# A change to a kernel

A Trainium2 kernel in Tile. Each change is traced through the code before it is run; then its result is given, and at the end why.

## The kernel

This version passes the check below.

~~~python
from contextlib import ExitStack
import concourse.bass as bass
import concourse.tile as tile
from concourse import mybir
from concourse.masks import make_identity
from concourse._compat import with_exitstack
F32 = mybir.dt.float32
BF16 = mybir.dt.bfloat16
FP8 = mybir.dt.float8e3
I32 = mybir.dt.int32
U32 = mybir.dt.uint32
U16 = mybir.dt.uint16
U8 = mybir.dt.uint8
AF = mybir.ActivationFunctionType
ALU = mybir.AluOpType
AX = mybir.AxisListType
P = 128
N_TOK, TOK_D = 32, 300
N_MH, EMB = 20, 64
ROW = EMB + 1
D1, D2, D3 = 1024, 512, 256
TOK_GROUP = 2
TOK_LAG = 3
TOK_BUFS = 6
HOT_BUFS = 2
FETCH_FROM = 4
FETCH_STEPS = 16.5
FETCH_AHEAD = {1: 25.0, 2: 19.5}
COLUMN_AHEAD = 4
COLUMN_LAG = 1
LOADS = 32
ROW_BYTES = 4 * TOK_D
WAKE = 27
EARLY = 3
BLOCK = 256
LAYER_TILES = 3
TWOS, ONES = 12, 8
SLOTS = 2 * LAYER_TILES
FRONT_STEPS = 24
FRONT_PACE = 2.0
TILE_STEPS = 10.4
TILE_STEPS_SUMS = 8.5
TILE_STEPS_LAST = 9.0
STORE_LAG = 2
HALF = P // 2
UPPER = 256.0
COUNT = 64.0
N_SMALL = 3 * N_MH + 4
ONEHOT = 6
SPLIT = 7
PART = 3 * SPLIT
STEPS = -(-HALF // ONEHOT)
TABLE_PACE = 1.5
LAYER_TIME = 2.5
SMALL = ("e1", "o4", "e2", "e3", "o1", "o2", "o3")
WIDE_IN_FRONT = ("mh1", "mh3", "oh2", "oh4")
COLUMN = {f: k * ROW for k, f in enumerate(("e1", "e2", "e3", "o1", "o2", "o3", "o4"))}
TOK_AT = 7 * ROW
WIDE_AT = COLUMN["o4"]
G_COLS = TOK_AT + TOK_D
IDX_MH = N_TOK
IDX_COLS = N_TOK + N_SMALL
@with_exitstack
def kernel_body(
    ctx: ExitStack,
    tc: tile.TileContext,
    idx: bass.AP,
    word: bass.AP,
    mh1: bass.AP,
    mh2: bass.AP,
    mh3: bass.AP,
    oh1: bass.AP,
    oh2: bass.AP,
    oh3: bass.AP,
    oh4: bass.AP,
    w1: bass.AP,
    b1: bass.AP,
    w2: bass.AP,
    b2: bass.AP,
    w3: bass.AP,
    b3: bass.AP,
    wd: bass.AP,
    bd: bass.AP,
    out: bass.AP,
):
    nc = tc.nc
    B = out.shape[0]
    NSUB, N = BLOCK // P, LAYER_TILES * P
    M1, M2, M3 = D1 // P, D2 // P, D3 // P
    tables = {"e1": mh1, "o4": oh4, "e2": mh2, "e3": mh3, "o1": oh1, "o2": oh2, "o3": oh3}
    slices, n_h = {}, 0
    for f in SMALL:
        n = -(-tables[f].shape[0] // P)
        slices[f] = (n_h, n_h + n)
        n_h += n
    tokp = ctx.enter_context(tc.tile_pool(name="tok", bufs=TOK_BUFS))
    const = ctx.enter_context(tc.tile_pool(name="const", bufs=1))
    idxp = ctx.enter_context(tc.tile_pool(name="idx", bufs=4))
    keyp = ctx.enter_context(tc.tile_pool(name="keys", bufs=1))
    scp = ctx.enter_context(tc.tile_pool(name="sc", bufs=2))
    ohp = ctx.enter_context(tc.tile_pool(name="onehot", bufs=HOT_BUFS))
    cp = ctx.enter_context(tc.tile_pool(name="counts", bufs=2))
    fp = ctx.enter_context(tc.tile_pool(name="fetched", bufs=2))
    gp = ctx.enter_context(tc.tile_pool(name="g", bufs=3))
    wp = ctx.enter_context(tc.tile_pool(name="wide", bufs=2))
    xp = ctx.enter_context(tc.tile_pool(name="x", bufs=1))
    hp = ctx.enter_context(tc.tile_pool(name="h", bufs=1))
    ps_h = ctx.enter_context(tc.tile_pool(name="ps_h", bufs=2, space=bass.MemoryType.PSUM))
    ps_c = ctx.enter_context(tc.tile_pool(name="ps_c", bufs=2, space=bass.MemoryType.PSUM))
    ps_g = ctx.enter_context(tc.tile_pool(name="ps_g", bufs=1, space=bass.MemoryType.PSUM))
    ps_v = ctx.enter_context(tc.tile_pool(name="ps_v", bufs=1, space=bass.MemoryType.PSUM))
    chunk_rows = [
        [(0, 300, 428)],
        [(0, 428, 556)],
        [(0, 556, 684)],
        [(1, 684, 748), (1 + EMB, 0, TOK_D - 2 * P)],
        [(0, TOK_D - 2 * P, TOK_D - P)],
        [(0, TOK_D - P, TOK_D)],
    ]
    chunk_k = [max(at + b - a for at, a, b in rows) for rows in chunk_rows]
    chunk_at = [1, 1 + 2 * ROW, 1 + 4 * ROW, WIDE_AT, G_COLS - 2 * P, G_COLS - P]
    NK = len(chunk_rows)
    N_EARLY = 3
    ident = const.tile([P, P], F32, name="ident")
    make_identity(nc, ident)
    ident_bf = const.tile([P, P], BF16, name="ident_bf")
    nc.vector.tensor_copy(ident_bf, ident)
    scale = const.tile([P, NK], F32, name="scale")
    nc.vector.memset(scale, 1.0)
    nc.vector.memset(scale[:, 0:1], 1.0 / N_MH)
    nc.vector.memset(scale[0:EMB, 1:2], 1.0 / N_MH)
    nc.vector.memset(scale[:, 4:6], 1.0 / N_TOK)
    nc.vector.tensor_reduce(scale[:, 3:4], ident[:, 0 : 1 + EMB], AX.X, ALU.add)
    nc.vector.tensor_scalar(
        scale[:, 3:4], scale[:, 3:4], 1.0 - 1.0 / N_TOK, 1.0 / N_TOK, op0=ALU.mult, op1=ALU.add
    )
    own = ps_v.tile([P, 512], F32, name="own")
    tok_sum = own[:, 128 : 128 + TOK_D]
    iota_i = keyp.tile([P, n_h], I32, name="iota_i", tag="low")
    nc.gpsimd.iota(iota_i, pattern=[[1, n_h]], base=0, channel_multiplier=0)
    iota_s = keyp.tile([P, n_h], BF16, name="iota_s", tag="keys")
    nc.vector.tensor_copy(iota_s, iota_i)
    nc.vector.tensor_copy(own[:, 0 : n_h // 2], iota_s.bitcast(F32))
    iota = own[:, 0 : n_h // 2].bitcast(BF16)
    first = const.tile([P, 2, N_SMALL], I32, name="first")
    lookups = [("e1", N_MH), ("e2", N_MH), ("e3", N_MH), ("o1", 1), ("o2", 1), ("o3", 1), ("o4", 1)]
    at = 0
    for f, n in lookups:
        nc.vector.memset(first[:, :, at : at + n], slices[f][0])
        at += n
    terms = const.tile([P, n_h, 3 * ROW], BF16, name="terms")
    minus_count = const.tile([P, P], BF16, name="minus_count")
    nc.vector.tensor_single_scalar(minus_count, ident, -1.0 / COUNT, op=ALU.mult)
    zeros = const.tile([P, ROW], F32, name="zeros")
    nc.vector.memset(zeros, 0.0)
    def load_tables(part0, tag):
        raw = hp.tile([P, PART, ROW], F32, name="raw", tag=tag)
        for f in SMALL:
            table, (h0, h1) = tables[f], slices[f]
            full, rest = divmod(table.shape[0], P)
            a, b = max(h0, part0), min(h0 + full, part0 + PART)
            if a < b:
                nc.sync.dma_start(
                    out=raw[:, a - part0 : b - part0, :],
                    in_=table[(a - h0) * P : (b - h0) * P, :].rearrange("(h p) d -> p h d", p=P),
                )
            if rest and part0 <= h0 + full < part0 + PART:
                nc.sync.dma_start(out=raw[rest:P, h0 + full - part0, :], in_=zeros[rest:P, :])
                nc.sync.dma_start(out=raw[0:rest, h0 + full - part0, :], in_=table[full * P :, :])
        return raw
    def convert_tables():
        tags = ("even", "odd")
        parts = range(0, n_h, PART)
        raws = [load_tables(parts[k], tags[k]) for k in range(2)]
        yield
        pieces = []
        for k, part0 in enumerate(parts):
            for at in range(part0, min(part0 + PART, n_h), SPLIT):
                pieces.append((k, at, min(at + SPLIT, part0 + PART, n_h)))
        def term(p, c):
            _, a, b = pieces[p]
            return terms[:, a:b, c * ROW : (c + 1) * ROW]
        def rows(p):
            k, a, b = pieces[p]
            return raws[k][:, a - parts[k] : b - parts[k], :]
        def make(p, c):
            if c == 0:
                nc.scalar.activation(term(p, 0), rows(p), AF.Copy, scale=COUNT)
                return
            _, a, b = pieces[p]
            left = ps_h.tile([P, SPLIT, ROW], F32, name="left", tag="ph")[:, 0 : b - a, :]
            nc.tensor.matmul(left, ident, rows(p), start=True, stop=False)
            for k in range(c):
                nc.tensor.matmul(left, minus_count, term(p, k), start=False, stop=(k == c - 1))
            nc.scalar.activation(term(p, c), left, AF.Copy, scale=COUNT)
        for step in range(len(pieces) + 2):
            for c in (2, 1, 0):
                if 0 <= step - c < len(pieces):
                    make(step - c, c)
            k, _, b = pieces[min(max(step - 2, 0), len(pieces) - 1)]
            if step >= 2 and b in parts and k + 2 < len(parts):
                raws.append(load_tables(parts[k + 2], tags[k % 2]))
            yield 1
    w1_sb = const.tile([P, NK, D1], F32, name="w1_sb")
    w2_sb = const.tile([P, M1, D2], F32, name="w2_sb")
    w3_sb = const.tile([P, M2, D3], F32, name="w3_sb")
    wd_sb = const.tile([P, M3], F32, name="wd_sb")
    b1_sb = const.tile([P, M1], F32, name="b1_sb")
    b2_sb = const.tile([P, M2], F32, name="b2_sb")
    b3_sb = const.tile([P, M3], F32, name="b3_sb")
    bd_sb = const.tile([1, 1], F32, name="bd_sb")
    def load_weights():
        nc.vector.memset(w1_sb[0:1, 3, :], 0.0)
        for k, rows in enumerate(chunk_rows):
            for at, a, b in rows:
                nc.sync.dma_start(out=w1_sb[at : at + b - a, k, :], in_=w1[a:b, :])
        nc.sync.dma_start(out=w2_sb, in_=w2.rearrange("(k p) m -> p k m", p=P))
        nc.sync.dma_start(out=w3_sb, in_=w3.rearrange("(k p) m -> p k m", p=P))
        for sb, dram in ((wd_sb, wd), (b1_sb, b1), (b2_sb, b2), (b3_sb, b3), (bd_sb, bd)):
            nc.sync.dma_start(out=sb, in_=dram)
    g_of = {}
    def features(t):
        if t not in g_of:
            g_of[t] = gp.tile([P, G_COLS], F32, name="g")
        return g_of[t]
    n_groups = N_TOK // TOK_GROUP
    n_all = B // P * n_groups + TOK_LAG
    summed = set()
    token_indices = {}
    def add_up(t, q, rows):
        a, b = rows
        if q == 0:
            nc.vector.tensor_add(tok_sum, a, b)
        else:
            nc.vector.tensor_add(tok_sum, tok_sum, a)
            to = tok_sum
            if q == n_groups - 1:
                to = features(t)[:, TOK_AT:G_COLS]
                summed.add(t)
            nc.vector.tensor_add(to, tok_sum, b)
    def tokens():
        under_way = []
        for n in range(n_all):
            if n < n_all - TOK_LAG:
                t, q = divmod(n, n_groups)
                it = token_indices[t // NSUB][:, t % NSUB, :].bitcast(U32)
                tok_rows = tokp.tile([P, TOK_GROUP * TOK_D], F32, name="tok_rows")
                rows = []
                for r in range(TOK_GROUP):
                    j = q * TOK_GROUP + r
                    if j == N_TOK - 1 and t in fetched:
                        rows.append(fetched.pop(t))
                        continue
                    rows.append(tok_rows[:, r * TOK_D : (r + 1) * TOK_D])
                    nc.gpsimd.indirect_dma_start(
                        out=rows[-1],
                        out_offset=None,
                        in_=word,
                        in_offset=bass.IndirectOffsetOnAxis(ap=it[:, j : j + 1], axis=0),
                    )
                under_way.append((t, q, rows))
            if n >= TOK_LAG:
                add_up(*under_way.pop(0))
            yield 1
    fetched, columns = {}, {}
    word_bytes = word.bitcast(U8).rearrange("n d -> (n d)").unsqueeze(0)
    def load_column(t):
        columns[t] = fp.tile([1, P], I32, name="column")
        nc.sync.dma_start(
            out=columns[t], in_=idx[t * P : (t + 1) * P, N_TOK - 1 : N_TOK].rearrange("n o -> o n")
        )
    def column_offsets(t):
        column = columns[t]
        low = ROW_BYTES & -ROW_BYTES
        nc.vector.tensor_single_scalar(column, column, ROW_BYTES // low, op=ALU.mult)
        nc.vector.tensor_single_scalar(column, column, low.bit_length() - 1, op=ALU.logical_shift_left)
    def fetch(t):
        rows = fp.tile([P, TOK_D], F32, name="fetched").bitcast(U8)
        column = columns.pop(t)
        for p0 in range(0, P, LOADS):
            _, values = nc.values_load_multi_w_load_instructions(
                column[:, p0 : p0 + LOADS],
                engines=[mybir.EngineType.SP],
                min_val=0,
                max_val=(word.shape[0] - 1) * ROW_BYTES,
                skip_runtime_bounds_check_because="the indices are rows of the table",
            )
            for i, value in enumerate(values):
                p = p0 + i
                nc.sync.dma_start(out=rows[p : p + 1, :], in_=word_bytes[:, bass.ds(value, ROW_BYTES)])
                if p == P - 1:
                    fetched[t] = rows.bitcast(F32)
                yield 1
    def load_indices(blk):
        b0 = blk * BLOCK
        it = idxp.tile([P, NSUB, N_TOK], I32, name="it")
        nc.sync.dma_start(
            out=it, in_=idx[b0 : b0 + BLOCK, 0:N_TOK].rearrange("(s p) c -> p s c", p=P)
        )
        ix = keyp.tile([P, 2, N_SMALL], I32, name="ix")
        nc.sync.dma_start(
            out=ix, in_=idx[b0 : b0 + BLOCK, IDX_MH:IDX_COLS].rearrange("(p f) c -> p f c", f=2)
        )
        token_indices[blk] = it
        return ix
    def lookup_keys(ix):
        low = keyp.tile([P, 2, N_SMALL], I32, name="low", tag="low")
        nc.vector.tensor_single_scalar(low, ix, P - 1, op=ALU.bitwise_and)
        nc.vector.tensor_single_scalar(ix, ix, 7, op=ALU.logical_shift_right)
        keys = keyp.tile([P, 2, 2 * N_SMALL], BF16, name="keys", tag="keys")
        view = keys.rearrange("p w (f c) -> p w f c", f=2)
        nc.vector.tensor_copy(view[:, 0], low)
        nc.vector.tensor_add(view[:, 1], ix, first)
        return keys
    def key_columns(keys):
        two = ps_c.tile([P, 2, 512], F32, name="pc")
        pk = two[:, 0, 0:P].bitcast(BF16).rearrange("p (w c) -> p w c", w=2)
        for w in range(2):
            nc.tensor.transpose(pk[:, w, :], keys[:, w, :], ident_bf)
        sc = scp.tile([P, P, 2, 2], BF16, name="sc")
        def evict():
            nc.vector.tensor_copy(
                sc.rearrange("p c w d -> p w c d"), pk.unsqueeze(3).to_broadcast([P, 2, P, 2])
            )
        return sc, evict
    def one_hots(sc, s, i):
        b = i * ONEHOT
        rows = min(ONEHOT, HALF - b)
        hot = ohp.tile([P, 2 * ONEHOT, n_h], BF16, name="hot")
        shape = [P, 2 * rows, n_h // 2, 2]
        at = s * HALF + b
        nc.vector.tensor_tensor(
            hot[:, 0 : 2 * rows, :].rearrange("p i (n d) -> p i n d", d=2),
            iota.rearrange("p (n d) -> p n d", d=2).unsqueeze(1).to_broadcast(shape),
            sc[:, at : at + rows].rearrange("p b w d -> p (b w) d").unsqueeze(2).to_broadcast(shape),
            ALU.is_equal,
        )
        upper = hot.rearrange("p (k w) n -> p k w n", w=2)[HALF:P, 0:rows, 0, 0:P]
        nc.scalar.activation(upper, upper, AF.Copy, scale=UPPER)
        return hot
    def counts(cnt, hot, i):
        b = i * ONEHOT
        rows = min(ONEHOT, HALF - b)
        n = rows // 2
        pc = ps_c.tile([P, 2, 512], F32, name="pc")
        for k in range(rows):
            at = k % n * n_h
            nc.tensor.matmul(
                pc[:, k // n, at : at + n_h], hot[:, 2 * k, 0:P], hot[:, 2 * k + 1, :], start=True, stop=True
            )
        nc.scalar.activation(
            cnt[:, :, b : b + rows].rearrange("l h (g k) -> l h g k", g=2),
            pc[:, :, 0 : n * n_h].rearrange("l g (k h) -> l h g k", h=n_h),
            AF.Copy,
        )
    def field_columns(g, pair):
        a, b = COLUMN[pair[0]], COLUMN[pair[-1]]
        by_field = g[:, 0:TOK_AT].rearrange("p (f d) -> p f d", d=ROW)
        return by_field[:, a // ROW : b // ROW + 1 : max((b - a) // ROW, 1)]
    def small_sums(t, cnt):
        by_slice = cnt.bitcast(FP8)
        for i in (0, 2, 4, 6):
            pair = SMALL[i : i + 2]
            n = len(pair)
            pg = ps_g.tile([P, 2, 3 * ROW], F32, name="pg")
            def evict(pair=pair, n=n, pg=pg):
                nc.vector.tensor_reduce(
                    field_columns(features(t), pair),
                    pg[:, 0:n, :].rearrange("p f (c d) -> p f d c", c=3),
                    AX.X,
                    ALU.add,
                )
            for j, f in enumerate(pair):
                h0, h1 = slices[f]
                for h in range(h0, h1):
                    nc.tensor.matmul(
                        pg[:, j, :], by_slice[:, h, :], terms[:, h, :], start=(h == h0), stop=(h == h1 - 1)
                    )
                    yield evict if f == pair[-1] and h == h1 - 1 else None
    def wide_term(g):
        wide = wp.tile([P, 1], F32, name="wide")
        nc.vector.tensor_reduce(
            wide,
            g[:, 2 * ROW - 1 : 8 * ROW - 1].rearrange("p (c d) -> p c d", d=2 * ROW)[:, :, 0:2],
            AX.XY,
            ALU.add,
        )
        nc.vector.tensor_add(g[:, WIDE_AT : WIDE_AT + 1], wide, g[:, 0:1])
    x_ring = xp.tile([P, SLOTS, NK, P], F32, name="x")
    class Block:
        def __init__(self, first, n):
            self.first, self.n, self.missing = first, n * P, NK * n
            at = first % SLOTS
            self.x = x_ring[:, at : at + n]
        def transpose(self, t, ks):
            at = t - self.first
            g = features(t)
            n = 3
            banks = len(ks) // n
            if banks > 1:
                two = ps_c.tile([P, 2, 512], F32, name="pc")
            else:
                two = ps_h.tile([P, 1, n * P], F32, name="pt", tag="ph")
            pt = two[:, :, 0 : n * P].rearrange("p a (c b) -> p a c b", c=n)
            for j, k in enumerate(ks):
                c = chunk_at[k]
                nc.tensor.transpose(pt[:, j // n, j % n, :], g[:, c : c + P], ident)
            self.missing -= len(ks)
            def evict():
                nc.vector.tensor_tensor(
                    self.x[:, at, ks[0] : ks[-1] + 1, :].rearrange("p (a c) b -> p a c b", a=banks),
                    pt,
                    scale[:, ks[0] : ks[-1] + 1]
                    .rearrange("p (a c) -> p a c", a=banks)
                    .unsqueeze(3)
                    .to_broadcast([P, banks, n, P]),
                    ALU.mult,
                )
            return evict
        def chunk(self, k):
            return self.x[: chunk_k[k], :, k, :]
        def wide(self):
            return self.x[0:1, :, 3, :]
    def early_part(block):
        part = []
        for pair in range(2):
            two = ps_c.tile([P, 2, 512], F32, name="pc")
            part += [two[:, 0, :], two[:, 1, :]]
        part.append(ps_g.tile([P, 2, 3 * ROW], F32, name="pg").rearrange("p f d -> p (f d)"))
        for m, to in enumerate(part):
            for k in range(N_EARLY):
                nc.tensor.matmul(
                    to[:, 0 : block.n],
                    w1_sb[: chunk_k[k], k, m * P : (m + 1) * P],
                    block.chunk(k)[:, 0],
                    start=(k == 0),
                    stop=False,
                )
        return part
    pending, rows_out, stores = [], [], []
    def flush_rows():
        while rows_out:
            rows_out.pop(0)()
    def flush_stores(all_of_them=False):
        for entry in list(stores):
            entry[0] -= 1
            if all_of_them or entry[0] < 0:
                stores.remove(entry)
                entry[1]()
    def flush_outputs():
        while pending:
            pending.pop(0)()
    def N_of(src):
        return src.shape[-1] * (src.shape[1] if len(src.shape) == 3 else 1)
    def layer(dst, weights, bias, srcs, n_out, part=None):
        n = N_of(srcs[0])
        for m in range(n_out):
            begun = part is not None and m < len(part)
            ph = part[m] if begun else ps_h.tile([P, N], F32, name="ph", tag="ph")
            for k, src in enumerate(srcs):
                if begun and k < N_EARLY:
                    continue
                if k == len(srcs) - 1:
                    flush_outputs()
                to = ph[:, 0:n]
                if len(src.shape) == 3:
                    to = to.rearrange("p (a b) -> p a b", b=P)
                nc.tensor.matmul(
                    to,
                    weights[: src.shape[0], k, m * P : (m + 1) * P],
                    src,
                    start=(k == 0),
                    stop=(k == len(srcs) - 1),
                )
                if k < len(srcs) - 1:
                    yield 1
            def evict(m=m, ph=ph):
                nc.scalar.activation(dst[:, m, 0:n], ph[:, 0:n], AF.Relu, bias=bias[:, m : m + 1])
            pending.append(evict)
            yield 1
    def mlp(block, part=None):
        n = block.n
        flush_rows()
        h1 = hp.tile([P, M1, N], F32, name="h1", tag="odd")
        yield from layer(h1, w1_sb, b1_sb, [block.chunk(k) for k in range(NK)], M1, part)
        h2 = hp.tile([P, M2, N], F32, name="h2", tag="even")
        yield from layer(h2, w2_sb, b2_sb, [h1[:, k, 0:n] for k in range(M1)], M2)
        flush_outputs()
        h3 = hp.tile([P, M3, N], F32, name="h3", tag="odd")
        yield from layer(h3, w3_sb, b3_sb, [h2[:, k, 0:n] for k in range(M2)], M3)
        po = ps_h.tile([1, N], F32, name="po", tag="ph")
        for k in range(M3):
            if k == M3 - 1:
                flush_outputs()
            nc.tensor.matmul(
                po[:, 0:n], wd_sb[:, k : k + 1], h3[:, k, 0:n], start=(k == 0), stop=(k == M3 - 1)
            )
            yield 1
        def finish():
            y = block.wide()
            nc.vector.tensor_add(y, po[:, 0:n].rearrange("o (a b) -> o a b", b=P), y)
            nc.scalar.activation(y, y, AF.Sigmoid, bias=bd_sb)
            b0 = block.first * P
            def store():
                nc.sync.dma_start(out=out[b0 : b0 + n, :].rearrange("(a b) o -> o a b", b=P), in_=y)
            stores.append([STORE_LAG, store])
        rows_out.append(finish)
    class Paced:
        def __init__(self, gen, size=1):
            self.gen, self.size, self.done = gen, size, 0
        def to(self, size):
            while self.done < size:
                work = next(self.gen, self)
                if work is self:
                    return
                self.done += (work or 0) * self.size
        def finish(self):
            for _ in self.gen:
                pass
    n_of = {f: slices[f][1] - slices[f][0] for f in SMALL}
    sizes_of_pairs = [sum(n_of[f] for f in SMALL[i : i + 2]) for i in (0, 2, 4, 6)]
    large = -(-sizes_of_pairs[1] // 6)
    early_sums = {1: sizes_of_pairs[0], 9: sizes_of_pairs[2], **{i: large for i in range(3, 7)}}
    early_sums[7] = sizes_of_pairs[1] - 5 * large
    late_sums = {2: large, 10: sizes_of_pairs[3]}
    sums_done = [0]
    for i in range(STEPS):
        sums_done.append(min(sums_done[-1] + early_sums.get(i, 0) + late_sums.get(i, 0), n_h))
    later = []
    def run_sums(gen, n, step, due):
        for _ in range(n):
            evict = next(gen, None)
            if evict:
                later.append((due, evict))
    def flush(step):
        for entry in [e for e in later if e[0] <= step]:
            later.remove(entry)
            entry[1]()
    tiles = B // P
    n_steps = tiles * STEPS + WAKE
    mlp_work = NK * M1 + M1 * M2 + M2 * M3 + M3
    sizes = [LAYER_TILES] * ((tiles - 2 * TWOS - ONES) // LAYER_TILES) + [2] * TWOS + [1] * ONES
    ends = [n for k, size in enumerate(sizes) for n in [sum(sizes[: k + 1])] * size]
    block_of = {}
    front = FRONT_STEPS * FRONT_PACE
    pace = (n_all - front) / (n_steps - FRONT_STEPS)
    def tokens_by(step):
        return min(FRONT_PACE * step, front + pace * (step - FRONT_STEPS))
    def summed_at(t):
        n = n_groups * (t + 1) + TOK_LAG
        return n / FRONT_PACE if n < front else FRONT_STEPS + (n - front) / pace
    fetches = [(summed_at(t) - FETCH_AHEAD[t % 3], t) for t in range(FETCH_FROM, tiles) if t % 3]
    fetching = []
    def speed(step):
        left = n_steps - step
        return 1 / (TILE_STEPS if left > WAKE else TILE_STEPS_SUMS if left > STEPS + EARLY else TILE_STEPS_LAST)
    def start(block):
        layers = Paced(mlp(block), LAYER_TIME * block.n / P)
        layers.total = mlp_work * layers.size
        return layers
    def block_for(t):
        if t not in block_of:
            n = ends[t] - t
            block = Block(t, n)
            block_of.update({t + k: block for k in range(n)})
        return block_of[t]
    ctx.enter_context(tc.manual_schedule())
    ix = load_indices(0)
    toks = Paced(tokens())
    tables_on_chip = convert_tables()
    next(tables_on_chip)
    tables_on_chip = Paced(tables_on_chip)
    sc, evict = key_columns(lookup_keys(ix))
    evict()
    hot = one_hots(sc, 0, 0)
    layers, cnt, sums, waiting, complete = None, None, None, [], []
    for step in range(n_steps):
        t, i = divmod(step, STEPS)
        s = t % NSUB
        blk = t // NSUB + 1
        more = blk * NSUB < tiles
        if i == 0:
            sums = small_sums(t - 1, cnt) if 1 <= t <= tiles else None
            if t < tiles:
                if s == 0 and t:
                    sc = next_sc
                cnt = cp.tile([P, n_h, HALF], U16, name="cnt", tag="counts")
        if t < tiles:
            hot_now = hot
            if more and s == 0 and i == 0:
                ix = load_indices(blk)
            if more and s == 0 and i == 8:
                next_keys = lookup_keys(ix)
            if i < STEPS - 1:
                hot = one_hots(sc, s, i + 1)
            elif t + 1 < tiles:
                hot = one_hots(next_sc if s == NSUB - 1 else sc, (s + 1) % NSUB, 0)
            flush_outputs()
            counts(cnt, hot_now, i)
            tables_on_chip.to(TABLE_PACE * (step - 2))
            if t == 1 and i == STEPS - 1:
                load_weights()
        else:
            flush_outputs()
        if sums:
            run_sums(sums, early_sums.get(i, 0), step, step)
        outputs = list(rows_out)
        if waiting and step >= waiting[0][0]:
            _, k, ks = waiting[0]
            if k in summed or ks[0] < N_EARLY and k == tiles - 1:
                waiting.pop(0)
                block = block_for(k)
                later.append((step, block.transpose(k, ks)))
                if not block.missing:
                    complete.append(block)
        if complete and layers is None:
            flush(step)
            block = complete.pop(0)
            layers, target = start(block), 0
        for at, t_f in fetches:
            if step == int(at) - COLUMN_AHEAD:
                load_column(t_f)
            if step == int(at) - COLUMN_LAG:
                column_offsets(t_f)
            if step == int(at):
                fetching.append((at, Paced(fetch(t_f))))
        for at, rows in list(fetching):
            rows.to(P * (step + 1 - at) / FETCH_STEPS)
            if step + 1 - at >= FETCH_STEPS:
                rows.finish()
                fetching.remove((at, rows))
        toks.to(tokens_by(step + 1))
        if t < tiles and more and s == 1 and i == (5 if t > 1 else 9):
            next_sc, evict = key_columns(next_keys)
            later.append((step, evict))
        ahead = 0
        if sums:
            ahead = n_h * (i + 1) / STEPS - sums_done[i + 1]
        if layers:
            target += mlp_work * LAYER_TIME * speed(step)
            layers.to(target + ahead)
            if layers.done >= layers.total:
                layers.finish()
                target -= layers.total
                layers = start(complete.pop(0)) if complete else None
        if sums:
            run_sums(sums, late_sums.get(i, 0), step, step + 1)
        flush(step)
        if outputs and rows_out[: len(outputs)] == outputs:
            flush_rows()
        flush_stores()
        if i == 0 and 2 <= t <= tiles + 1:
            wide_term(features(t - 2))
            if t - 2 < tiles - 1:
                waiting.append((step + 2, t - 2, range(NK)))
            else:
                waiting.append((step + 1, t - 2, range(N_EARLY)))
                waiting.append((step + 2, t - 2, range(N_EARLY, NK)))
        if step == n_steps - EARLY:
            part = early_part(block_of[tiles - 1])
    while complete or layers:
        if layers:
            layers.finish()
        layers = Paced(mlp(complete.pop(0))) if complete else None
    for _, k, ks in waiting:
        block = block_for(k)
        block.transpose(k, ks)()
    Paced(mlp(block, part)).finish()
    flush_rows()
    flush_stores(True)
def kernel(**inputs):
    import numpy as np
    import concourse.bacc as bacc
    from concourse.bass_utils import run_bass_kernel_spmd
    a = {k: np.asarray(v) for k, v in inputs.items()}
    def w(name):
        return a["L0_rec_" + name]
    batch = a["r_token_idx"].shape[0]
    indices = [a["r_token_idx"], a["r_mh1_idx"], a["r_mh2_idx"], a["r_mh3_idx"]]
    indices += [a[f"r_oh{i}_idx"][:, None] for i in (1, 2, 3, 4)]
    laid = {"idx": np.concatenate(indices, axis=1), "word_emb": w("word_emb")}
    for t in ("mh1", "mh2", "mh3", "oh1", "oh2", "oh3", "oh4"):
        row = [w("emb_" + t), w("wide_" + t)]
        laid[t] = np.concatenate(row[::-1] if t in WIDE_IN_FRONT else row, axis=1)
    for i in (1, 2, 3):
        laid[f"W{i}"] = w(f"W{i}")
        laid[f"b{i}"] = w(f"b{i}").reshape(-1, P).T
    laid["Wd"] = w("Wd").reshape(-1, P).T
    laid["bd"] = w("bd").reshape(1, 1)
    nc = bacc.Bacc("TRN2", target_bir_lowering=False, num_devices=1)
    arrays, args = {}, []
    for name, x in laid.items():
        x = np.ascontiguousarray(x)
        arrays[f"in_{name}_dram"] = x
        args.append(
            nc.dram_tensor(
                f"in_{name}_dram", x.shape, mybir.dt.from_np(x.dtype), kind="ExternalInput"
            ).ap()
        )
    args.append(nc.dram_tensor("out_0_dram", (batch, 1), F32, kind="ExternalOutput").ap())
    with tile.TileContext(nc) as tc:
        kernel_body(tc, *args)
    r = run_bass_kernel_spmd(nc, [arrays], core_ids=[0])
    return r.results[0]["out_0_dram"]
~~~

## The check

Each version is built for the chip and then run in the instruction-level simulator with its race detector on. The run must end, and the outputs must be finite and agree with the reference within bounds. A version can fail by a data race, a semaphore race, a deadlock, NaN or inf, wrong values, a read of memory that it has not written, or a refusal by the build. The simulator fills memory that was never written with NaN and refuses most reads of bytes that still belong to an earlier tile. Tile gives a tile its slot at its first write; tiles of one tag take their slots in the order in which the code first writes them, while other ready work may be reordered; a deadlock over slots is found when the kernel is built.

## Change 1, to the kernel above

~~~diff
--- before.py
+++ after.py
@@ -461,6 +461,8 @@
                 if begun and k < N_EARLY:
                     continue
                 if k == len(srcs) - 1:
+                    if m:
+                        flush_rows()
                     flush_outputs()
                 to = ph[:, 0:n]
                 if len(src.shape) == 3:
@@ -475,31 +477,38 @@
                 if k < len(srcs) - 1:
                     yield 1
             def evict(m=m, ph=ph):
-                nc.scalar.activation(dst[:, m, 0:n], ph[:, 0:n], AF.Relu, bias=bias[:, m : m + 1])
+                nc.scalar.activation(dst()[:, m, 0:n], ph[:, 0:n], AF.Relu, bias=bias[:, m : m + 1])
             pending.append(evict)
             yield 1
     def mlp(block, part=None):
         n = block.n
-        flush_rows()
-        h1 = hp.tile([P, M1, N], F32, name="h1", tag="odd")
+        hidden = {}
+        def h(name, m, tag):
+            def get():
+                if name not in hidden:
+                    hidden[name] = hp.tile([P, m, N], F32, name=name, tag=tag)
+                return hidden[name]
+            return get
+        h1, h2, h3 = h("h1", M1, "odd"), h("h2", M2, "even"), h("h3", M3, "odd")
         yield from layer(h1, w1_sb, b1_sb, [block.chunk(k) for k in range(NK)], M1, part)
-        h2 = hp.tile([P, M2, N], F32, name="h2", tag="even")
-        yield from layer(h2, w2_sb, b2_sb, [h1[:, k, 0:n] for k in range(M1)], M2)
+        yield from layer(h2, w2_sb, b2_sb, [h1()[:, k, 0:n] for k in range(M1)], M2)
         flush_outputs()
-        h3 = hp.tile([P, M3, N], F32, name="h3", tag="odd")
-        yield from layer(h3, w3_sb, b3_sb, [h2[:, k, 0:n] for k in range(M2)], M3)
-        po = ps_h.tile([1, N], F32, name="po", tag="ph")
-        for k in range(M3):
-            if k == M3 - 1:
-                flush_outputs()
-            nc.tensor.matmul(
-                po[:, 0:n], wd_sb[:, k : k + 1], h3[:, k, 0:n], start=(k == 0), stop=(k == M3 - 1)
-            )
-            yield 1
+        yield from layer(h3, w3_sb, b3_sb, [h2()[:, k, 0:n] for k in range(M2)], M3)
         def finish():
+            flush_outputs()
+            po = ps_h.tile([1, N], F32, name="po", tag="ph")
+            po = po[:, 0:n].rearrange("o (a b) -> o a b", b=P)
             y = block.wide()
-            nc.vector.tensor_add(y, po[:, 0:n].rearrange("o (a b) -> o a b", b=P), y)
-            nc.scalar.activation(y, y, AF.Sigmoid, bias=bd_sb)
+            nc.tensor.matmul(po, ident[0:1, 0:1], y, start=True, stop=False)
+            for k in range(M3):
+                nc.tensor.matmul(
+                    po,
+                    wd_sb[:, k : k + 1],
+                    h3()[:, k, 0:n].rearrange("p (a b) -> p a b", b=P),
+                    start=False,
+                    stop=(k == M3 - 1),
+                )
+            nc.scalar.activation(y, po, AF.Sigmoid, bias=bd_sb)
             b0 = block.first * P
             def store():
                 nc.sync.dma_start(out=out[b0 : b0 + n, :].rearrange("(a b) o -> o a b", b=P), in_=y)
@@ -538,7 +547,7 @@
             entry[1]()
     tiles = B // P
     n_steps = tiles * STEPS + WAKE
-    mlp_work = NK * M1 + M1 * M2 + M2 * M3 + M3
+    mlp_work = NK * M1 + M1 * M2 + M2 * M3
     sizes = [LAYER_TILES] * ((tiles - 2 * TWOS - ONES) // LAYER_TILES) + [2] * TWOS + [1] * ONES
     ends = [n for k, size in enumerate(sizes) for n in [sum(sizes[: k + 1])] * size]
     block_of = {}
@@ -613,10 +622,9 @@
                 later.append((step, block.transpose(k, ks)))
                 if not block.missing:
                     complete.append(block)
-        if complete and layers is None:
-            flush(step)
-            block = complete.pop(0)
-            layers, target = start(block), 0
+                    completed = step
+        if complete and layers is None and step > completed:
+            layers, target = start(complete.pop(0)), 0
         for at, t_f in fetches:
             if step == int(at) - COLUMN_AHEAD:
                 load_column(t_f)
~~~

### Trace

1. The hunks in order.
   - `layer`: at the last `k`, `if m: flush_rows()` now runs before `flush_outputs()`.
   - `evict` writes `dst()[...]`, so the hidden tile is made at its first eviction.
   - `mlp`: the opening `flush_rows()` goes. h1 and h3 (tag "odd") and h2 (tag "even") become lazy getters in `hp`, which has bufs=1.
   - The `po` matmuls move from `mlp` into `finish`. `finish` opens with `flush_outputs()`, takes `po` (tag "ph", `ps_h`, bufs=2), adds a matmul of `y` by `ident[0:1, 0:1]`, and the sigmoid reads `po`.
   - `mlp_work` loses M3.
   - Main loop: `completed = step`; a block starts only when `step > completed`, and `flush(step)` goes.

2. Lazy getters: can a read precede creation? `[h1()[:, k, 0:n] ...]` is evaluated after the first layer is exhausted. The eviction of m=0 was flushed by m=1's last k, so h1 exists and holds data. Its m=7 part may still be pending, and it is flushed at the latest at h2's m=0, k=7, before the only matmul that reads it. `h2()` is evaluated after the explicit `flush_outputs()`, when all four evictions are issued. Names and shapes agree: [P, 8, N], [P, 4, N], [P, 2, N]. No unwritten read arises here.

3. The new matmul: `ident[0:1, 0:1]` is a 1x1 fp32 stationary operand in SBUF and `y = block.wide()` is [1, n, P] on partition 0. The output `po` is [1, n, P], at most 384 fp32, within one bank. The group starts with `start=True` on `y`, and the two wd matmuls accumulate over the same columns, so the value is y + wd·h3. The sigmoid then reads PSUM and writes `y` in SBUF after that matmul has read it; ScalarE may read PSUM per the Trainium skill's PSUM page. Legal, and the sum is the same as before.

4. Work count: 6·8 + 8·4 + 4·2 = 48 + 32 + 8 = 88. The layers yield 48, 32 and 8 times, so `layers.done` reaches 88·size, which equals `layers.total`. This closes.

5. Start of a block: `completed` is set wherever `complete.append(block)` happens, so it is bound before use. The transposes' evictions sit in `later` with due step `step`, and `flush(step)` near the end of that step issues them. Starting a step later therefore sees x written. In the chained path, `start(complete.pop(0))` only builds a generator, which first runs in the next step. The name `block` used at the end still comes from `block = block_for(k)`. No fault here.

6. Question: who holds the "odd" slot when the next block's h1 is first written? The order must be h3(b) written, h3(b) read by `po`, then h1(b+1) written. The read of h3(b) now sits in `finish`. The first write of h1(b+1) is the m=0 eviction, which waits in `pending`. But `finish` itself begins with `flush_outputs()`, which issues whatever is in `pending`. If that includes h1(b+1)'s eviction, the code's order becomes h1(b+1) first write, then the matmuls with `h3()`.

7. Can `finish` run with that eviction pending? When a block ends in step s, `finish` is appended inside `layers.to` or `layers.finish()`, after `outputs` was taken. In step s+1 `outputs` holds it, and the early `flush_outputs()` issues h3's last eviction. Then `layers.to(target + ahead)` runs, and near the end of the step `flush_rows()` runs. If no next block is active, `pending` is empty and all is well. If the next block was chained in step s, its first yields happen in step s+1 before `flush_rows()`.

8. Does chaining occur? STEPS = ceil(64/6) = 11, so tiles arrive about every 11 steps. A block costs about 10.4 steps per tile. Three-tile blocks take 31.2 of 33 steps, so most of them start from idle. After the last two-tile block (20.8 steps), the first one-tile block completes only about 11 steps later, so it waits about 9.8 steps and is chained by `layers = start(complete.pop(0)) if complete else None`. The following one-tile blocks gain less than a step each and stay chained. The step from three-tile to two-tile blocks gives about 9.2 of lag, so several two-tile blocks are chained too.

9. Trip through step s+1 for a chained one-tile block. `target` is a remainder r plus 88·2.5/10.4 = 21.15. Each yield is worth 2.5. With r = 0 and `ahead` = 0, the loop `while self.done < size` makes 9 yields.
   - Yields 1 to 5 are m=0, k=0..4.
   - Yield 6 is m=0, k=5: `if m` is false and `flush_outputs()` finds nothing. The eviction of h1 m=0 is appended.
   - Yields 7 to 9 are m=1, k=0..2, so m=1's `ph` has been first written.

   With r larger, 12 yields reach m=1, k=5, where `if m: flush_rows()` calls `finish` from inside, with the same eviction pending. `ahead` varies with `i` and the table sizes, which come from input shapes not printed; a strongly negative value could keep one link below 6 yields. The links fall at drifting values of `i`, and there are many of them.

10. Follow the slots. The tag "ph" has two slots. In order of first writes: `ph` m=0 of h1 takes one, `ph` m=1 takes the other, and `po` is third. `finish` issues, in order: the activation writing h1 (m=0), then the `po` matmuls.
    - h1's first write needs the single "odd" slot, held by h3(b) until all its readers finish, the `po` matmuls among them.
    - The first `po` matmul needs a "ph" slot. The m=0 tile is released only after its eviction, which is the h1 activation.
    - The m=1 tile is released only after its own eviction, which also writes h1.

    So activation h1 → h3 release → `po` matmul → "ph" slot → activation h1. It is a closed cycle, and reordering other ready work does not break it.

11. Does any earlier flush save it? The step's first `flush_outputs()` comes before the eviction exists. `flush_rows()` in the layer is skipped at m=0. The removed lines did the separating: `po` used to be issued inside `mlp(b)`, so h3 was read before h1(b+1) was written. Nothing printed replaces that order.

12. Remaining place: the tail. `Paced(mlp(block, part)).finish()` with an earlier `finish` left over would have m=0 and m=1 in `part` banks, so `po` could find a "ph" slot; the cycle is weaker there. That does not undo step 10.

13. Weighing: steps 2 to 5 close. Step 10 is a slot cycle between "odd" and "ph", formed at the handover of chained short blocks and fixed by the order in which the code writes the tiles. The forecast is a deadlock found when the kernel is built. The only doubt is whether `ahead` holds every chained link under six yields, which is unlikely over so many links.

Verdict before the run: it deadlocks (chance of passing: 8 in 100).

### Result

The version deadlocked.

~~~text
DeadlockException: Deadlock detected!
Tile h1_72308 (needed by I-72309, InstActivation from kernel.py::480) is waiting for a slot of tag 'odd' of pool 'h' (bufs=1); all of that tag's slots are held by h3_72141.
Tile po_72310 (needed by I-72311, InstMatmult from kernel.py::502) is waiting for a slot of tag 'ph' of pool 'ps_h' (bufs=2); all of that tag's slots are held by ph_72297, ph_72304.
Tile tok_rows_72544 (needed by I-72547, InstDMACopy from kernel.py::255) is waiting for a slot of tag 'tok_rows' (without tag= or offset=, a tile's tag is its name) of pool 'tok' (bufs=6); all of that tag's slots are held by tok_rows_72280, tok_rows_72288, tok_rows_72402, tok_rows_72437, tok_rows_72446, tok_rows_72487.
If the tiles on a line above must be live at the same time, raise bufs= for their tag or give some of them another tag.
  line 709, in kernel: with tile.TileContext(nc) as tc:
~~~

## Trying a fix

Step 10 found this cycle: h3_72141 holds 'odd', ph_72297 and ph_72304 hold 'ph', and h1_72308 and po_72310 wait. `po` must be written before the next block's m=1 `ph`; merely reordering `flush_rows()` and `flush_outputs()` at m=1 would leave both slots taken.

~~~diff
--- before.py
+++ after.py
@@ -462,6 +462,4 @@
                     continue
                 if k == len(srcs) - 1:
-                    if m:
-                        flush_rows()
                     flush_outputs()
                 to = ph[:, 0:n]
@@ -477,4 +475,5 @@
                 if k < len(srcs) - 1:
                     yield 1
+            flush_rows()
             def evict(m=m, ph=ph):
                 nc.scalar.activation(dst()[:, m, 0:n], ph[:, 0:n], AF.Relu, bias=bias[:, m : m + 1])
~~~

At m=0, `flush_outputs()` issues h3's last eviction, then `finish` writes `po` into the second 'ph' slot before h1's eviction is queued. A `finish` at the end of a step now meets at most a partial m=0, with nothing of h1 pending. The final block follows the same order. Remaining risks are the 1x1 fp32 matmul, which the build never reached, and the last tile's `pt`, whose eviction is independent of this cycle. Chance of passing: 85 in 100.

The patched version passed the check.

The patch cures the fault for the check; it was not run on a chip. It keeps `po` in `finish`, but in the code's order `po` now comes right after m=0's matmuls at the latest, not after m=1's first five. "At m=0, `flush_outputs()` issues h3's last eviction" is false for the links inside the step loop: there the step's first `flush_outputs()` has already issued it, and the call at m=0 does so only in the drain after the loop. "which the build never reached" is false: I-72311 is the 1x1 matmul at line 502, traced before the deadlock. Neither hunk was tested alone.

## Why change 1 failed

The slot counts, `bufs=1` and `bufs=2`, are the code's; the deciding rule is the one stated under the check, that slots are given at first write and, within a tag, in code order. The kernel before the change issued the `po` matmuls inside `mlp`, before the next block began.

On a chip. The build stops while the instructions are being ordered, so no program exists and nothing reaches a chip.

The trace in hindsight. The forecast of the trace was right, by the right cause. Step 10 decided it, using the nine yields of step 9.

Step 1 is false in "a block starts only when `step > completed`": that test guards the start from idle alone, and the chained start of step 5 has none.

Step 2 is false where it says "the only matmul that reads it": h1's m=7 part is read by four matmuls, one for each m of h2.

Step 13 is false in "under six yields": the cycle needs the second `ph`, first written at yield seven. At six, one 'ph' slot is still unclaimed and `po` could take it (not run).

The doubt about `ahead`, whose table sizes are not printed, is settled: at least one link went far enough. The message shows no fault in step 12's tail. The patch also changes the order there, so its pass does not test that step.

To carry over. When a slot's last reader is moved into a deferred callback, list the first writes that the code issues ahead of it, those of the callback's own flushes included, and check that the reader's output tile can still get a slot while the next user of that slot waits.
